# A change to a kernel

A Trainium2 kernel in raw Bass. Each change is traced through the code before it is run; then its result is given, and at the end why.

## The inputs

From the reference program:

~~~python
kernel_name = 'mk_early_fusion_d2_tok_img768_r4_ed4753'
~~~

The reference program's inputs, by name, type and shape:

~~~text
x: float32 [2, 32, 128, 128]
txt: float32 [2, 32, 192]
L0_tok_conv_w: float32 [128, 32, 8, 8]
L0_tok_conv_b: float32 [128]
L0_tok_ln1_g: float32 [2, 128]
L0_tok_ln1_b: float32 [2, 128]
L0_tok_qkv_w: float32 [2, 128, 1536]
L0_tok_out_w: float32 [2, 512, 128]
L0_tok_out_b: float32 [2, 128]
L0_tok_ln2_g: float32 [2, 128]
L0_tok_ln2_b: float32 [2, 128]
L0_tok_ff1_w: float32 [2, 128, 512]
L0_tok_ff1_b: float32 [2, 512]
L0_tok_ff2_w: float32 [2, 512, 128]
L0_tok_ff2_b: float32 [2, 128]
L0_tok_lnf_g: float32 [128]
L0_tok_lnf_b: float32 [128]
L0_tok_head_w: float32 [128, 192]
L0_tok_head_b: float32 [192]
L0_attn_w_qkv: float32 [576, 192]
L0_attn_w_proj: float32 [192, 192]
L0_attn_b_proj: float32 [192]
L0_ffn_norm_w: float32 [192]
L0_ffn_router_w: float32 [8, 192]
L0_ffn_gate_w: float32 [8, 384, 192]
L0_ffn_up_w: float32 [8, 384, 192]
L0_ffn_down_w: float32 [8, 192, 384]
L1_attn_ln1_g: float32 [8, 192]
L1_attn_ln1_b: float32 [8, 192]
L1_attn_qw: float32 [8, 12, 16, 16]
L1_attn_qb: float32 [8, 12, 16]
L1_attn_kw: float32 [8, 12, 16, 16]
L1_attn_kb: float32 [8, 12, 16]
L1_attn_vw: float32 [8, 12, 16, 16]
L1_attn_vb: float32 [8, 12, 16]
L1_attn_ln2_g: float32 [8, 192]
L1_attn_ln2_b: float32 [8, 192]
L1_attn_w1: float32 [8, 768, 192]
L1_attn_b1: float32 [8, 768]
L1_attn_w2: float32 [8, 192, 768]
L1_attn_b2: float32 [8, 192]
L1_ffn_gate_weight: float32 [8, 192]
L1_ffn_w1: float32 [8, 192, 768]
L1_ffn_b1: float32 [8, 768]
L1_ffn_w2: float32 [8, 768, 192]
L1_ffn_b2: float32 [8, 192]
~~~

## The kernel

This version passes the check below. Parts that the changes do not touch are left out, as marked.

~~~python
from contextlib import ExitStack
import numpy as np
import concourse.bass as bass
from concourse import mybir
F32 = mybir.dt.float32
F32R = mybir.dt.float32r
I32 = mybir.dt.int32
ALU = mybir.AluOpType
ACT = mybir.ActivationFunctionType
AX = mybir.AxisListType
B = 2
D = 192
CH = (128, 64)
TILE = 96
NT = 3
TILES = B * NT
TOK = NT * TILE
IMG = 256
TXT = TOK - IMG
DT, T_LAYERS, T_HEADS, T_DH, T_FF = 128, 2, 8, 64, 512
INNER = T_HEADS * T_DH
PATCH_K = 32 * 8 * 8
PK = PATCH_K // 128
PATCH_LOADS = 4
T_ROWS = (TILE, TILE, IMG - 2 * TILE)
IC = INNER // 128
FC = T_FF // 128
HEADS, DH = 12, 16
E1, F1, F1C = 8, 384, 3
LAYERS, MLP, MLPC = 8, 768, 6
GROUPS = HEADS // 2
STACK = 64
SHIFT_ROW = 48
QUADS = 3
E2, H2, H2C = 8, 768, 6
CAPACITY = 2
PICKED = B * TOK * CAPACITY
C_CONVB = 0
C_T = 1
C_T_N = 4 + FC
C_LNF = C_T + T_LAYERS * C_T_N
C_NORMW = C_LNF + 2
C_N = C_NORMW + 2
P_N = 4
M_B1 = 4
M_N = M_B1 + MLPC
def build(nc, a, out, stop=99):
    ctx = ExitStack()
    def sb(name, shape, dt=F32):
        return ctx.enter_context(nc.sbuf_tensor(name, shape, dt))
    def sem(name):
        return ctx.enter_context(nc.semaphore(name))
    with ctx:
        bank = ctx.enter_context(nc.psum_tensor("bank", [128, 8, 512], F32))
# ... lines 55 to 63 left out
        carrier = sb("carrier", [1, 1])
        cols = sb("cols", [128, C_N])
        H = sb("H", [TILE, TILES, D])
        xn = sb("xn", [TILE, TILES, D])
        xT = sb("xT", [128, 2, B, TOK])
        stats = sb("stats", [TILE, TILES, 6])
        mv = sb("mv", [TILE, TILES, 2])
        veps = sb("veps", [TILE, TILES])
        rstd = sb("rstd", [TILE, TILES])
        consts_ready = sem("consts_ready")
        pool_const = sem("pool_const")
        masks_ready = sem("masks_ready")
        cols_in = sem("cols_in")
        link = sem("link")
        var_ready = sem("var_ready")
        rstd_ready = sem("rstd_ready")
        pool_step = sem("pool_step")
        normed = sem("normed")
        turned = sem("turned")
        xT_ready = sem("xT_ready")
        stored = sem("stored")
        NORM_T = 0
        NORM_A = 2 * T_LAYERS + 1
        NORM_M = NORM_A + 1
        NORM_R = NORM_M + 2
        NORM_E = NORM_R + 1
        TURN_A = NORM_A
        def turn_base(n_tok, n_full):
            return n_tok * B + n_full * 2 * B
        n_link = [0]
        def linked(dve, ins):
            n_link[0] += 1
            ins.then_inc(link, 1)
            dve.wait_ge(link, n_link[0])
        def loop_linker(dve, signal, base):
            n = [0]
            def step(ins):
                n[0] += 1
                ins.then_inc(signal, 1)
                dve.wait_ge(signal, base + n[0])
            return step, n
        def norm_stats(dve, step, src, rows, norm, rms=False):
# ... lines 106 to 117 left out
            last.then_inc(var_ready, 1)
        def norm_rstd(pool, norm, eps, n_step):
            pool.wait_ge(var_ready, norm + 1)
            nc.gpsimd.tensor_tensor(veps[:, :], mv[:, :, 1], eps[:, :], ALU.add).then_inc(pool_step, 1)
            pool.wait_ge(pool_step, n_step + 1)
            nc.gpsimd.tensor_tensor(rstd[:, :], veps[:, :], minus_half[:, :], ALU.pow).then_inc(rstd_ready, 1)
        def norm_apply(dve, src, dst, rows, norm):
            dve.wait_ge(rstd_ready, norm + 1)
            for i in range(TILES):
                r = rows[i % NT]
                nc.vector.tensor_scalar(dst(i), src(i), mv[0:r, i, 0:1], rstd[0:r, i:i + 1],
                                        ALU.subtract, ALU.mult).then_inc(normed, 1)
        def turn(pe, src, rows, chunks, signal, base, first=4):
            for b in range(B):
                for c in range(chunks):
                    for j in range(NT):
                        i = b * NT + j
                        r = rows[j]
                        if c == 0:
                            pe.wait_ge(signal, base + i + 1)
                        last = nc.tensor.transpose(bank[0:CH[c], first + b * chunks + c, j * TILE:j * TILE + r],
                                                   src[0:r, i, c * 128:c * 128 + CH[c]], ident[0:r, 0:r])
                    last.then_inc(turned, 1)
# ... lines 141 to 155 left out
        a_w = sb("a_w", [128, 2, 3 * D])
        a_proj_w = sb("a_proj_w", [128, 2, D])
        a_row = sb("a_row", [TILE, D])
        router_w = sb("router_w", [128, 2, E1])
        gate_up_w = sb("gate_up_w", [128, 2, 2 * F1])
# ... lines 161 to 165 left out
        l_qkv_w = sb("l_qkv_w", [128, 2, 3 * 128])
        w1 = sb("w1", [128, 2, MLP])
        w2 = sb("w2", [128, MLPC, D])
        gate2_w = sb("gate2_w", [128, 2, E2])
# ... lines 170 to 172 left out
        def tb(name, shape, dt=F32):
            return stage.enter_context(nc.sbuf_tensor(name, shape, dt))
# ... lines 175 to 183 left out
        X = tb("X", [TILE, TILES, DT])
# ... lines 185 to 226 left out
        def tok_tile(t, i):
            return t[0:T_ROWS[i % NT], i, :]
# ... lines 229 to 357 left out
        def tokenizer_scalar(act):
# ... lines 359 to 362 left out
            for l in range(T_LAYERS):
# ... lines 364 to 387 left out
                for c in range(FC):
                    act.wait_ge(tff1_done, l * FC + c + 1)
                    nc.scalar.activation(tqT[:, c, :, :].rearrange("p b n -> p (b n)"), bank[:, c, :], ACT.Gelu,
                                         bias=cols[:, c0 + 4 + c:c0 + 5 + c]).then_inc(tff1_act, 1)
        def tokenizer_pool(pool):
            for n in range(2 * T_LAYERS + 1):
                norm_rstd(pool, n, eps5, n)
        def tokenizer_vector(dve):
            def step(ins):
                linked(dve, ins)
# ... lines 398 to 405 left out
            for l in range(T_LAYERS):
# ... lines 407 to 418 left out
                for c in range(IC):
                    dve.wait_ge(tkT_done, l * IC + c + 1)
                    nc.vector.tensor_reduce(tk_max[:, c, :], bank[:, 4 + c, :].rearrange("p (b n) -> p b n", b=B),
                                            AX.X, ALU.max, negate=True).then_inc(tk_maxed, 1)
                for i in range(TILES):
                    r = T_ROWS[i % NT]
# ... lines 425 to 472 left out
        def lb(name, shape, dt=F32):
            return later.enter_context(nc.sbuf_tensor(name, shape, dt))
# ... lines 475 to 493 left out
        def rb(name, shape, dt=F32):
            return layer_tensors.enter_context(nc.sbuf_tensor(name, shape, dt))
        R = rb("R", [TILE, TILES, D])
# ... lines 497 to 509 left out
        a_kv_done = sem("a_kv_done")
# ... lines 511 to 519 left out
        def attn_sync(sp):
            sp.dma_start(a_w[:, 0, :], a["a_w"][0:128]).then_inc(a_in, 16)
            sp.dma_start(a_w[0:64, 1, :], a["a_w"][128:D]).then_inc(a_in, 16)
            sp.dma_start(a_proj_w[:, 0, :], a["a_proj_w"][0:128]).then_inc(a_in, 16)
            sp.dma_start(a_proj_w[0:64, 1, :], a["a_proj_w"][128:D]).then_inc(a_in, 16)
            sp.dma_start(a_row[:, :], a["a_row"].to_broadcast([TILE, D])).then_inc(a_in, 16)
        def two_chunks(out_ap, lhs, rhs):
            for c in range(2):
                last = nc.tensor.matmul(out_ap, lhs(c), rhs(c), start=(c == 0), stop=(c == 1))
            return last
        def attn_tensor(pe):
            turn(pe, xn, full, 2, normed, NORM_A * TILES)
            pe.wait_ge(a_in, 80)
            pe.wait_ge(xT_ready, turn_base(TURN_A, 1))
            for m in range(2):
                for b in range(B):
                    last = two_chunks(bank[0:CH[m], 2 * m + b, 0:TOK],
                                      lambda c: a_w[0:CH[c], c, m * 128:m * 128 + CH[m]],
                                      lambda c: xT[0:CH[c], c, b, :])
                last.then_inc(a_q_done, 1)
            for i in range(TILES):
                b, j = divmod(i, NT)
                if i >= 4:
                    pe.wait_ge(a_kv_ready, i - 3)
                two_chunks(bank[0:TILE, 4 + i % 4, 0:2 * D], lambda c: xT[0:CH[c], c, b, j * TILE:(j + 1) * TILE],
                           lambda c: a_w[0:CH[c], c, D:3 * D]).then_inc(a_kv_done, 1)
            for b in range(B):
                for m in range(2):
                    n = CH[m]
                    if b == 0:
                        pe.wait_ge(a_qT_ready, m + 1)
                    else:
                        pe.wait_ge(a_ctx_ready, m + 1)
                    pe.wait_ge(a_kabs_ready, (b + 1) * NT)
                    for j in range(NT):
                        i = b * NT + j
                        nc.tensor.matmul(bank[0:n, m, 0:n], a_kv[:, i, m * 128:m * 128 + n],
                                         a_kv[:, i, D + m * 128:D + m * 128 + n], start=(j == 0), stop=(j == NT - 1))
# ... lines 558 to 561 left out
            for b in range(B):
                for m in range(2):
# ... lines 564 to 567 left out
                    nc.tensor.matmul(bank[0:n, 4 + b * 2 + m, 0:TOK], a_ctx[0:n, b, m, 0:n], a_qT[0:n, m, b, :],
                                     start=True, stop=True).then_inc(a_att_done, 1)
            for i in range(TILES):
                b, j = divmod(i, NT)
# ... lines 572 to 576 left out
        def attn_scalar(act):
# ... lines 578 to 581 left out
            for i in range(TILES):
                act.wait_ge(a_kv_done, i + 1)
                nc.scalar.activation(a_kv[:, i, :], bank[0:TILE, 4 + i % 4, 0:2 * D], ACT.Copy).then_inc(a_kv_ready, 1)
            for b in range(B):
# ... lines 586 to 590 left out
            def step(ins):
                linked(dve, ins)
# ... lines 593 to 635 left out
        def load_gate_up(sp, e):
            sp.dma_start(gate_up_w[:, 0, :], a["gate_up_a"][e]).then_inc(gate_up_in, 16)
            sp.dma_start(gate_up_w[0:64, 1, :], a["gate_up_b"][e]).then_inc(gate_up_in, 16)
        def dyn(t, e):
            return t[bass.ds(e, 1)].squeeze(0)
        def mix_sync(sp):
            sp.dma_start(router_w[:, 0, :], a["router"][0:128]).then_inc(router_in, 16)
            sp.dma_start(router_w[0:64, 1, :], a["router"][128:D]).then_inc(router_in, 16)
            load_gate_up(sp, 0)
            sp.dma_start(down_w[:, :, :], a["down"][0]).then_inc(down_in, 16)
        def mix_sync_loop(sp):
            with sp.Fori(0, E1 - 1) as e:
                sp.wait_ge(up_done, e * F1C + F1C)
                sp.dma_start(gate_up_w[:, 0, :], a["gate_up_a"][bass.ds(e + 1, 1)].rearrange("e p n -> (e p) n")).then_inc(gate_up_in, 16)
                sp.dma_start(gate_up_w[0:64, 1, :], a["gate_up_b"][bass.ds(e + 1, 1)].rearrange("e p n -> (e p) n")).then_inc(gate_up_in, 16)
                sp.wait_ge(down_done, e * TILES + TILES)
                sp.dma_start(down_w[:, :, :], a["down"][bass.ds(e + 1, 1)].rearrange("e p c n -> (e p) c n")).then_inc(down_in, 16)
        def mix_tensor(pe):
            turn(pe, xn, full, 2, normed, (NORM_M + 1) * TILES)
            pe.wait_ge(router_in, 32)
            pe.wait_ge(xT_ready, turn_base(TURN_A, 2))
            for i in range(TILES):
                b, j = divmod(i, NT)
                last = two_chunks(bank[0:TILE, 6, i * E1:(i + 1) * E1], lambda c: xT[0:CH[c], c, b, j * TILE:(j + 1) * TILE],
                                  lambda c: router_w[0:CH[c], c, :])
            last.then_inc(router_done, 1)
            with pe.Fori(0, E1) as e:
                pe.wait_ge(gate_up_in, e * 32 + 32)
                for m in range(F1C):
                    for up, signal in ((0, gate_done), (1, up_done)):
                        u = 2 * m + up
                        if u == 3 or u == 5:
                            pe.wait_ge(silu_done, e * F1C + (u - 3) // 2 + 1)
                        if u == 4:
                            pe.wait_ge(mid_ready, e * F1C + 1)
                        for b in range(B):
                            last = two_chunks(bank[:, 2 * (u % 3) + b, 0:TOK],
                                              lambda c: gate_up_w[0:CH[c], c, up * F1 + m * 128:up * F1 + (m + 1) * 128],
                                              lambda c: xT[0:CH[c], c, b, :])
                        last.then_inc(signal, 1)
                pe.wait_ge(down_in, e * 16 + 16)
                pe.wait_ge(mid_ready, e * F1C + F1C)
                for i in range(TILES):
                    b, j = divmod(i, NT)
                    if i >= 2:
                        pe.wait_ge(m_added, e * TILES + i - 1)
                    for c in range(F1C):
                        last = nc.tensor.matmul(bank[0:TILE, 6 + i % 2, 0:D], hidT[:, c, b, j * TILE:(j + 1) * TILE],
                                                down_w[:, c, :], start=(c == 0), stop=(c == F1C - 1))
                    last.then_inc(down_done, 1)
        def mix_scalar(act):
            act.wait_ge(m_exp_in, 1)
            nc.scalar.activation(m_work[:, :, :], m_work[:, :, :], ACT.Exp).then_inc(m_exp_done, 1)
            with act.Fori(0, E1) as e:
                for m in range(F1C):
                    act.wait_ge(gate_done, e * F1C + m + 1)
                    if m >= 2:
                        act.wait_ge(mid_ready, e * F1C + m - 1)
                    nc.scalar.activation(siluT[:, m % 2, :, :], bank[:, 2 * (2 * m % 3):2 * (2 * m % 3) + 2, 0:TOK],
                                         ACT.Silu).then_inc(silu_done, 1)
        def mix_pool(pool):
            norm_rstd(pool, NORM_M, eps5, NORM_M)
            norm_rstd(pool, NORM_M + 1, eps6, NORM_M + 1)
        def softmax8(dve, step, logits, exp_in, exp_done, out_ap, shape):
            step(nc.vector.tensor_reduce(m_one[:, :], logits, AX.X, ALU.max))
            nc.vector.tensor_tensor(m_work[:, :, :], logits, m_one[:, :].unsqueeze(2).to_broadcast(shape),
                                    ALU.subtract).then_inc(exp_in, 1)
            dve.wait_ge(exp_done, 1)
            step(nc.vector.tensor_reduce(m_one[:, :], m_work[:, :, :], AX.X, ALU.add))
            step(nc.vector.reciprocal(m_two[:, :], m_one[:, :]))
            step(nc.vector.tensor_tensor(m_p[:, :, :], m_work[:, :, :], m_two[:, :].unsqueeze(2).to_broadcast(shape), ALU.mult))
        def mix_vector(dve):
            def step(ins):
                linked(dve, ins)
# ... lines 710 to 721 left out
            def best(src, dst):
                step(nc.vector.tensor_reduce(m_one[:, :], src[:, :, :], AX.X, ALU.max))
                step(nc.vector.tensor_tensor(m_work[:, :, :], src[:, :, :], m_one[:, :].unsqueeze(2).to_broadcast(shape),
                                             ALU.is_equal))
                step(nc.vector.tensor_tensor(m_work[:, :, :], m_work[:, :, :], rank, ALU.mult))
                step(nc.vector.tensor_reduce(m_one[:, :], m_work[:, :, :], AX.X, ALU.max))
                step(nc.vector.tensor_tensor(dst[:, :, :], m_work[:, :, :], m_one[:, :].unsqueeze(2).to_broadcast(shape),
                                             ALU.is_equal))
# ... lines 730 to 734 left out
            with dve.Fori(0, E1) as e:
# ... lines 736 to 741 left out
                for i in range(TILES):
                    dve.wait_ge(down_done, e * TILES + i + 1)
                    nc.vector.scalar_tensor_tensor(H[:, i, :], bank[0:TILE, 6 + i % 2, 0:D],
                                                   m_prob[:, bass.ds(e, 1), i:i + 1].rearrange("p e i -> p (e i)"), H[:, i, :],
                                                   ALU.mult, ALU.add).then_inc(m_added, 1)
            dve.wait_ge(m_added, E1 * TILES)
        def pair(name):
            return [sem(f"{name}{b}") for b in range(B)]
# ... lines 750 to 779 left out
        up_done1 = pair("up_done1")
# ... lines 781 to 785 left out
        ROWS = NT * GROUPS
        SHIFTS = GROUPS // 2
        STEPS = QUADS * NT
        UNITS = 2 * STEPS
        STACKS = 2 * GROUPS
        MERGE_AT, APPLY_AT, UP_AT, DOWN_AT = 1, 4, 6, 13
        VALUES_AT = 1
        SIDE = 6
        class Steps:
            def norm(self, b, n, second): pass
            def apply(self, b, n, second): pass
            def turn(self, b, n, second): pass
            def clear(self, b, n): pass
            def values(self, b, n, j): pass
            def split(self, b, n, j): pass
            def stack(self, b, n, u): pass
            def row(self, b, n, u): pass
            def shift(self, b, n, t): pass
            def scores(self, b, n, k): pass
            def exps(self, b, n, k): pass
            def weigh(self, b, n, k): pass
            def collect(self, b, n, o): pass
            def turn_back(self, b, n, o): pass
            def merge(self, b, n, o): pass
            def up(self, b, n, m): pass
            def down(self, b, n, j): pass
        def project(s, b, n):
            s.norm(b, n, 0)
            s.apply(b, n, 0)
            s.turn(b, n, 0)
            for j in range(NT):
                s.values(b, n, j)
                s.split(b, n, j)
            for u in range(STACKS):
                s.stack(b, n, u)
        def mlp(s, b, n):
            s.turn_back(b, n, QUADS - 1)
            s.merge(b, n, QUADS - 1)
            s.norm(b, n, 1)
            s.apply(b, n, 1)
            s.turn(b, n, 1)
            for m in range(MLPC):
                s.up(b, n, m)
            for j in range(NT):
                s.down(b, n, j)
# ... lines 831 to 880 left out
        def begin(s):
            project(s, 0, 0)
            half(s, 0, 0, None, 0)
        def body(s, n):
            half(s, 1, n, n, n + 1)
            half(s, 0, n + 1, n, n + 1)
        def end(s):
            half(s, 1, LAYERS - 1, LAYERS - 1, None)
            mlp(s, 1, LAYERS - 1)
        def one(name, n):
            t = a[name][bass.ds(n, 1)] if not isinstance(n, int) else a[name][n:n + 1]
            return t.rearrange("e p n -> (e p) n")
        def load_w1(sp, n):
            sp.dma_start(w1[:, 0, :], one("w1_a", n)).then_inc(w1_in, 16)
            sp.dma_start(w1[0:64, 1, :], one("w1_b", n)).then_inc(w1_in, 16)
        def load_w2(sp, n):
            sp.dma_start(w2[:, :, :].rearrange("p c n -> p (c n)"), one("w2", n)).then_inc(w2_in, 16)
        def load_qkv(sp, n):
            sp.dma_start(l_qkv_w[:, 0, :], one("qkv_a", n)).then_inc(l_qkv_in, 16)
            sp.dma_start(l_qkv_w[0:64, 1, 0:3 * CH[1]], one("qkv_b", n)).then_inc(l_qkv_in, 16)
        def load_project_vectors(sp, n):
            sp.dma_start(p_cols[:, :], one("p_cols", n)).then_inc(l_pvec_in, 16)
            sp.dma_start(p_row[:, :], one("p_row", n).to_broadcast([TILE, 3 * D])).then_inc(l_pvec_in, 16)
        def load_mlp_vectors(sp, n):
            sp.dma_start(m_cols[:, :], one("m_cols", n)).then_inc(l_mvec_in, 16)
            sp.dma_start(m_row[:, :], one("m_row", n).to_broadcast([TILE, D])).then_inc(l_mvec_in, 16)
        def layers_sync(sp):
            load_qkv(sp, 0)
            load_project_vectors(sp, 0)
            load_mlp_vectors(sp, 0)
            load_w1(sp, 0)
            load_w2(sp, 0)
        def layers_sync_loop(sp):
            with sp.Fori(0, LAYERS - 1) as n:
# ... lines 915 to 917 left out
                load_project_vectors(sp, n + 1)
                sp.wait_ge(up_done1[1], n * MLPC + MLPC)
                load_w1(sp, n + 1)
                sp.wait_ge(gelu_ready[1], n * MLPC + MLPC)
# ... lines 922 to 925 left out
            n = LAYERS - 1
            sp.wait_ge(up_done1[1], n * MLPC + MLPC)
            load_w1(sp, n + 1)
            sp.wait_ge(down_done1[1], n * NT + NT)
# ... lines 930 to 935 left out
        def layers_tensor(pe):
            class Tensor(Steps):
                def turn(self, b, n, second):
                    pe.wait_ge(l_normed[b], 2 * n + second + 1)
                    for c in range(2):
                        for j in range(NT):
                            last = nc.tensor.transpose(bank[0:CH[c], SIDE + c, j * TILE:(j + 1) * TILE],
                                                       xn[:, b * NT + j, c * 128:c * 128 + CH[c]], ident[0:TILE, 0:TILE])
                        last.then_inc(l_turned[b], 1)
                def values(self, b, n, j):
                    if j == 0:
                        pe.wait_ge(l_qkv_in, n * 32 + 32)
                        pe.wait_ge(l_xT[b], 4 * n + 2)
                    else:
                        pe.wait_ge(qkv_ready[b], n * NT + j)
                    for c in range(2):
                        last = nc.tensor.matmul(bank[0:TILE, SIDE + c, 0:3 * CH[c]], xT[0:CH[c], c, b, j * TILE:(j + 1) * TILE],
                                                l_qkv_w[0:CH[c], c, 0:3 * CH[c]], start=True, stop=True)
                    last.then_inc(qkv_done[b], 1)
                def turn_parts(self, dst, which, g):
                    for j in range(NT):
                        parts = qk_parts[:, which, j, 2 * g:2 * g + 2, :].rearrange("p h r -> p (h r)")
                        last = nc.tensor.matmul(dst[:, j * TILE:(j + 1) * TILE], parts, ident_r[:, :], start=True, stop=True)
                    return last
                def stack(self, b, n, u):
                    g, which = divmod(u, 2)
                    if u == 0:
                        pe.wait_ge(lo_ready[b], n * NT + NT)
                    if g >= 1:
                        pe.wait_ge((q_ready, k_ready)[which][b], n * GROUPS + g)
                    self.turn_parts(bank[:, SIDE + u % 2, 0:TOK], which, g).then_inc(stack_done[b], 1)
                def row(self, b, n, u):
                    g, j = divmod(u, NT)
                    if u == 0:
                        pe.wait_ge(q_ready[b], n * GROUPS + GROUPS)
                        pe.wait_ge(k_ready[b], n * GROUPS + GROUPS)
                    if u >= 2:
                        pe.wait_ge(row_taken[b], n * ROWS + u - 1)
                    for r in range(2):
                        rows = slice(STACK * r, STACK * r + STACK)
                        last = nc.tensor.matmul(bank[0:TILE, 2 * (u % 2) + r, 0:TOK], q_stack[rows, g, b, j * TILE:(j + 1) * TILE],
                                                k_stack[rows, g, b, :], start=True, stop=True)
                    last.then_inc(row_scores[b], 1)
                def shift(self, b, n, t):
                    if t < 2:
                        pe.wait_ge(row_taken[b], n * ROWS + ROWS - 1 + t)
                    else:
                        pe.wait_ge(shift_ready[b], n * SHIFTS + t - 1)
                    for h in range(2):
                        last = self.turn_parts(bank[:, 2 * (t % 2) + h, 0:TOK], 0, 2 * t + h)
                    last.then_inc(shift_done[b], 1)
# ... lines 987 to 1000 left out
                def weigh(self, b, n, k):
                    quad, t = divmod(k, NT)
                    if t == 0 and quad >= 2:
                        pe.wait_ge(o_added[b], n * QUADS + quad - 1)
                    pe.wait_ge(probs_ready[b], n * UNITS + 2 * k + 2)
                    for r in range(4):
                        last = nc.tensor.matmul(bank[32 * r:32 * r + 32, 4 + quad % 2, 0:TOK], v_ext[:, b * NT + t, 4 * quad + r, :],
                                                probs[:, (2 * k + r // 2) % 4, r % 2, :], start=(t == 0), stop=(t == NT - 1))
                    last.then_inc(pv_done[b], 1)
                def turn_back(self, b, n, o):
                    pe.wait_ge(o_copied[b], n * QUADS + o + 1)
                    for j in range(NT):
                        last = nc.tensor.transpose(bank[0:TILE, 4 + o % 2, j * 128:(j + 1) * 128],
                                                   oT[:, o % 2, j * TILE:(j + 1) * TILE], ident[:, :])
                    last.then_inc(o_turned[b], 1)
                def up(self, b, n, m):
                    if m == 0:
                        pe.wait_ge(w1_in, n * 32 + 32)
                        pe.wait_ge(l_xT[b], 4 * n + 4)
                    if m >= 2:
                        pe.wait_ge(gelu_ready[b], n * MLPC + m - 1)
                    two_chunks(bank[:, SIDE + m % 2, 0:TOK], lambda c: w1[0:CH[c], c, m * 128:(m + 1) * 128],
                               lambda c: xT[0:CH[c], c, b, :]).then_inc(up_done1[b], 1)
                def down(self, b, n, j):
                    if j == 0:
                        pe.wait_ge(w2_in, n * 16 + 16)
                        pe.wait_ge(gelu_ready[b], n * MLPC + MLPC)
                    if j == 2:
                        pe.wait_ge(r_ready[b], n * NT + 1)
                    for c in range(MLPC):
                        last = nc.tensor.matmul(bank[0:TILE, SIDE + j % 2, 0:D], hidT[:, c, 0, j * TILE:(j + 1) * TILE], w2[:, c, :],
                                                start=(c == 0), stop=(c == MLPC - 1))
                    last.then_inc(down_done1[b], 1)
            s = Tensor()
            pe.wait_ge(presets, 5)
# ... lines 1036 to 1039 left out
        def layers_scalar(act):
            class Scalar(Steps):
                def clear(self, b, n):
                    act.wait_ge(shift_done[b], n * SHIFTS + SHIFTS)
                def split(self, b, n, j):
                    act.wait_ge(qkv_ready[b], n * NT + j + 1)
                    for which, dst in ((0, qk_parts[:, 0, j, :, 0:32].rearrange("p h (r d) -> p h r d", d=DH)),
                                       (1, qk_parts[:, 1, j, :, :].rearrange("p h (r d) -> p h r d", d=DH)[:, :, 0:3:2, :])):
                        src = qk_sum[:, which, j, :].rearrange("p (h d) -> p h d", d=DH)
                        last = nc.scalar.activation(dst, src.unsqueeze(2).to_broadcast([TILE, HEADS, 2, DH]), ACT.Copy)
                    last.then_inc(hi_ready[b], 1)
                def stack(self, b, n, u):
                    if u % 2 == 0:
                        act.wait_ge(stack_done[b], n * STACKS + u + 1)
                        nc.scalar.activation(q_stack[:, u // 2, b, :], bank[:, SIDE, 0:TOK], ACT.Copy).then_inc(q_ready[b], 1)
                def shift(self, b, n, t):
                    act.wait_ge(shift_done[b], n * SHIFTS + t + 1)
                    nc.scalar.activation(q_stack[:, 2 * t:2 * t + 2, b, :], bank[:, 2 * (t % 2):2 * (t % 2) + 2, 0:TOK],
                                         ACT.Copy).then_inc(shift_ready[b], 1)
                def exps(self, b, n, k):
                    for u in (2 * k, 2 * k + 1):
                        act.wait_ge(scores_done[b], n * UNITS + u + 1)
                        if u >= 4:
                            act.wait_ge(pv_done[b], n * STEPS + (u - 4) // 2 + 1)
                        nc.scalar.activation(probs[:, u % 4, :, :], bank[0:TILE, 2 * (u % 2):2 * (u % 2) + 2, 0:TOK], ACT.Exp,
                                             scale=float(DH) ** -0.5).then_inc(probs_ready[b], 1)
                def up(self, b, n, m):
                    if m == 0:
                        act.wait_ge(l_mvec_in, n * 32 + 32)
                    act.wait_ge(up_done1[b], n * MLPC + m + 1)
                    nc.scalar.activation(hidT[:, m, 0, :], bank[:, SIDE + m % 2, 0:TOK], ACT.Gelu,
                                         bias=m_cols[:, M_B1 + m:M_B1 + m + 1]).then_inc(gelu_ready[b], 1)
# ... lines 1072 to 1075 left out
            end(s)
        def layers_pool(pool):
            class Pool(Steps):
                def norm(self, b, n, second):
                    t = slice(b * NT, (b + 1) * NT)
                    k = 2 * n + second + 1
                    pool.wait_ge(l_var[b], k)
                    nc.gpsimd.tensor_tensor(veps[:, t], mv[:, t, 1], eps5[:, t], ALU.add).then_inc(l_eps[b], 1)
                    pool.wait_ge(l_eps[b], k)
                    nc.gpsimd.tensor_tensor(rstd[:, t], veps[:, t], minus_half[:, t], ALU.pow).then_inc(l_rstd[b], 1)
                def split(self, b, n, j):
                    pool.wait_ge(hi_ready[b], n * NT + j + 1)
                    for which, low in ((0, 2), (1, 1)):
                        view = qk_parts[:, which, j, :, :]
                        last = nc.gpsimd.tensor_tensor(view[:, :, DH * low:DH * (low + 1)],
                                                       qk_sum[:, which, j, :].rearrange("p (h d) -> p h d", d=DH),
                                                       view[:, :, 0:DH].bitcast(F32), ALU.subtract)
                    last.then_inc(lo_ready[b], 1)
# ... lines 1094 to 1099 left out
        def layers_vector(dve):
            class Vector(Steps):
                def norm(self, b, n, second):
                    for i in range(b * NT, (b + 1) * NT):
                        last = nc.vector.bn_stats(stats[:, i, :], R[:, i, :])
                    self.step(last)
                    nc.vector.memset(carrier[:, :], 0.0)
                    for i in range(b * NT, (b + 1) * NT):
                        last = nc.vector.bn_aggr(mv[:, i, :], stats[:, i, :])
                    last.then_inc(l_var[b], 1)
                def apply(self, b, n, second):
                    dve.wait_ge(l_rstd[b], 2 * n + second + 1)
                    for i in range(b * NT, (b + 1) * NT):
                        last = nc.vector.tensor_scalar(xn[:, i, :], R[:, i, :], mv[:, i, 0:1], rstd[:, i:i + 1],
                                                       ALU.subtract, ALU.mult)
                    last.then_inc(l_normed[b], 1)
# ... lines 1116 to 1130 left out
                def clear(self, b, n):
                    dve.wait_ge(shift_done[b], n * SHIFTS + SHIFTS)
                    nc.vector.memset(qk_parts[:, 0, :, :, SHIFT_ROW:SHIFT_ROW + 1].bitcast(F32), 0.0)
                def values(self, b, n, j):
                    dve.wait_ge(qkv_done[b], n * NT + j + 1)
                    for c in range(2):
                        r, h = CH[c], CH[c] // DH
                        src = bank[0:TILE, SIDE + c, 0:3 * r].rearrange("p (w f) -> p w f", w=3)
                        bias = p_row[:, :].rearrange("p (w f) -> p w f", w=3)[:, :, 128 * c:128 * c + r]
                        nc.vector.tensor_tensor(qk_sum[:, :, j, 128 * c:128 * c + r], src[:, 0:2, :], bias[:, 0:2, :], ALU.add)
                        last = nc.vector.tensor_tensor(v_ext[:, b * NT + j, 8 * c:8 * c + h, 0:DH],
                                                       src[:, 2, :].rearrange("p (h d) -> p h d", d=DH),
                                                       bias[:, 2, :].rearrange("p (h d) -> p h d", d=DH), ALU.add)
                    last.then_inc(qkv_ready[b], 1)
                def stack(self, b, n, u):
                    if u % 2 == 1:
                        dve.wait_ge(stack_done[b], n * STACKS + u + 1)
                        nc.vector.tensor_copy(k_stack[:, u // 2, b, :], bank[:, SIDE + 1, 0:TOK]).then_inc(k_ready[b], 1)
                def row(self, b, n, u):
                    g, j = divmod(u, NT)
                    dve.wait_ge(row_scores[b], n * ROWS + u + 1)
                    nc.vector.tensor_reduce(qk_parts[:, 0, j, 2 * g:2 * g + 2, SHIFT_ROW], bank[0:TILE, 2 * (u % 2):2 * (u % 2) + 2, 0:TOK],
                                            AX.X, ALU.max, negate=True).then_inc(row_taken[b], 1)
                def collect(self, b, n, o):
                    dve.wait_ge(pv_done[b], n * STEPS + (o + 1) * NT)
                    nc.vector.tensor_copy(oT[:, o % 2, :], bank[:, 4 + o % 2, 0:TOK]).then_inc(o_copied[b], 1)
                def merge(self, b, n, o):
                    dve.wait_ge(o_turned[b], n * QUADS + o + 1)
                    src = bank[0:TILE, 4 + o % 2, 0:NT * 128].rearrange("p (j h d) -> p j h d", j=NT, d=32)
                    self.step(nc.vector.reciprocal(o_rec[:, :, :], src[:, :, :, DH]))
                    self.step(nc.vector.tensor_tensor(o_tmp[:, :, :, :], src[:, :, :, 0:DH],
                                                      o_rec[:, :, :].unsqueeze(3).to_broadcast([TILE, NT, 4, DH]), ALU.mult))
                    dst = R[:, b * NT:(b + 1) * NT, o * 64:(o + 1) * 64].rearrange("p j (h d) -> p j h d", d=DH)
                    nc.vector.tensor_tensor(dst, dst, o_tmp[:, :, :, :], ALU.add).then_inc(o_added[b], 1)
                    if o == QUADS - 1:
                        dve.wait_ge(o_added[b], n * QUADS + QUADS)
                def down(self, b, n, j):
                    dve.wait_ge(down_done1[b], n * NT + j + 1)
                    if j == 0:
                        dve.wait_ge(r_biased[b], n + 1)
                    nc.vector.tensor_tensor(R[:, b * NT + j, :], R[:, b * NT + j, :], bank[0:TILE, SIDE + j % 2, 0:D],
                                            ALU.add).then_inc(r_ready[b], 1)
                    if j == NT - 1:
                        dve.wait_ge(r_ready[b], n * NT + NT)
            def step(ins):
                linked(dve, ins)
# ... lines 1177 to 1196 left out
        LINKS = 2 * (2 + 2 * QUADS)
        up2_done = sem("up2_done")
        act2_ready = sem("act2_ready")
        down2_done = sem("down2_done")
        def mlp_tensor(pe, e):
            pe.wait_ge(w1_in, (e + LAYERS) * 32 + 32)
            for m in range(MLPC):
                if m == 3:
                    pe.wait_ge(act2_ready, e * MLPC + 1)
                if m >= 4:
                    pe.wait_ge(act2_ready, e * MLPC + m - 3)
                for b in range(B):
                    last = two_chunks(bank[:, 2 * (m % 4) + b, 0:TOK], lambda c: w1[0:CH[c], c, m * 128:(m + 1) * 128],
                                      lambda c: xT[0:CH[c], c, b, :])
                last.then_inc(up2_done, 1)
            pe.wait_ge(w2_in, (e + LAYERS) * 16 + 16)
            pe.wait_ge(act2_ready, e * MLPC + MLPC)
            for i in range(TILES):
                b, j = divmod(i, NT)
                for c in range(MLPC):
                    last = nc.tensor.matmul(bank[0:TILE, 2 + i, 0:D], hidT[:, c, b, j * TILE:(j + 1) * TILE], w2[:, c, :],
                                            start=(c == 0), stop=(c == MLPC - 1))
                last.then_inc(down2_done, 1)
        raw = lb("raw", [TILE, E2, TILES, D])
        s_score = lb("s_score", [TILE, E2, TILES])
        s_mark = lb("s_mark", [TILE, E2, TILES])
# ... lines 1223 to 1248 left out
        BITS = 30
        EARLY = 5
        def mix2_sync(sp):
            sp.dma_start(gate2_w[:, 0, :], a["gate2"][0:128]).then_inc(g_in, 16)
            sp.dma_start(gate2_w[0:64, 1, :], a["gate2"][128:D]).then_inc(g_in, 16)
            sp.dma_start(b2_rows[:, :], a["mix_b2"]).then_inc(g_in, 16)
            sp.dma_start(b1_cols[:, :, :], a["mix_b1"]).then_inc(g_in, 16)
        def mix2_store(sp):
            for b in range(B):
                sp.wait_ge(y_ready, (b + 1) * NT)
                sp.dma_start(out[b].rearrange("(j p) d -> p j d", p=TILE), H[:, b * NT:(b + 1) * NT, :]).then_inc(stored, 16)
            sp.wait_ge(stored, 16 * B)
        def mix2_tensor(pe):
            turn(pe, xn, full, 2, normed, NORM_E * TILES)
            pe.wait_ge(g_in, 64)
            pe.wait_ge(xT_ready, turn_base(TURN_A, 3))
            for i in range(TILES):
                b, j = divmod(i, NT)
                last = two_chunks(bank[0:TILE, 0, i * E2:(i + 1) * E2], lambda c: xT[0:CH[c], c, b, j * TILE:(j + 1) * TILE],
                                  lambda c: gate2_w[0:CH[c], c, :])
            last.then_inc(g_logits, 1)
            pe.wait_ge(g_exp_in, 1)
            def experts(first, end):
                with pe.Fori(first, end) as e:
                    mlp_tensor(pe, e)
                    pe.wait_ge(raw_ready, e * TILES + 4)
            experts(0, EARLY)
            pe.wait_ge(raw_ready, EARLY * TILES)
            pe.wait_ge(ties_marked, 1)
            mark = s_mark[:, :, :].rearrange("p e i -> p (e i)")
            nc.tensor.matmul(bank[0:TILE, 0, 0:E2 * TILES], lower[0:TILE, :], mark, start=True, stop=True)
            nc.tensor.matmul(bank[0:TILE, 1, 0:E2 * TILES], ones[0:TILE, 0:TILE], mark, start=True, stop=True).then_inc(ties_ranked, 1)
            pe.wait_ge(gate_ready, 1)
            for i in range(TILES):
# ... lines 1283 to 1286 left out
            experts(EARLY, E2)
            pe.wait_ge(raw_ready, E2 * TILES)
            for i in range(TILES):
                b, j = divmod(i, NT)
                nc.tensor.matmul(bank[0:TILE, i, 0:D], s_gateT[:, b, j * TILE:(j + 1) * TILE], b2_rows[:, :],
                                 start=True, stop=True).then_inc(bias_done, 1)
        def mix2_scalar(act):
            act.wait_ge(g_exp_in, 1)
            nc.scalar.activation(m_work[:, :, :], m_work[:, :, :], ACT.Exp).then_inc(g_exp_done, 1)
            act.wait_ge(g_in, 64)
            with act.Fori(0, E2) as e:
# ... lines 1298 to 1301 left out
                for i in range(TILES):
                    act.wait_ge(down2_done, e * TILES + i + 1)
                    nc.scalar.activation(raw[:, bass.ds(e, 1), i, :].rearrange("p e d -> p (e d)"), bank[0:TILE, 2 + i, 0:D],
                                         ACT.Copy).then_inc(raw_ready, 1)
        def mix2_pool(pool):
            norm_rstd(pool, NORM_E, eps5, NORM_E)
            for t in range(BITS):
                pool.wait_ge(bits_counted, t + 1)
                nc.gpsimd.partition_all_reduce(s_total[:, :], s_count[:, :], TILE, bass.bass_isa.ReduceOp.add).then_inc(bits_total, 1)
            pool.wait_ge(bits_counted, BITS + 1)
            nc.gpsimd.partition_all_reduce(s_total[:, :], s_count[:, :], TILE, bass.bass_isa.ReduceOp.add).then_inc(bits_total, 1)
        def mix2_vector(dve):
            def step(ins):
                linked(dve, ins)
# ... lines 1316 to 1351 left out
            dve.wait_ge(gate_turned, 1)
            nc.vector.tensor_copy(s_gateT[:, :, :], bank[0:E2, 2:4, 0:TOK]).then_inc(gateT_ready, 1)
            dve.wait_ge(gate_ready, 1)
            with dve.Fori(0, E2) as e:
# ... lines 1356 to 1366 left out
        def dbg(sp):
            for q, v in ((txt_in, 32), (g_in, 64), (router_in, 32), (gate_up_in, 32), (down_in, 16), (a_in, 80), (l_qkv_in, 32), (l_pvec_in, 32), (l_mvec_in, 32), (w1_in, 32), (w2_in, 16)):
                sp.wait_ge(q, v)
            sp.wait_ge({1: h_tok, 2: h_attn, 3: m_added, 4: h_layers}[stop], {1: TILES, 2: TILES, 3: TILES * E1, 4: 1}[stop])
            for b in range(B):
                sp.dma_start(out[b].rearrange("(j p) d -> p j d", p=TILE), H[:, b * NT:(b + 1) * NT, :]).then_inc(stored, 16)
            sp.wait_ge(stored, 16 * B)
        @block.sync
        def _(sp):
            sp.dma_start(cols[:, :], a["cols"]).then_inc(cols_in, 16)
            tokenizer_sync(sp)
            attn_sync(sp)
            mix_sync(sp)
            layers_sync(sp)
            mix2_sync(sp)
            if stop > 2:
                mix_sync_loop(sp)
            if stop > 3:
                layers_sync_loop(sp)
            if stop > 4:
                mix2_store(sp)
            else:
                dbg(sp)
        @block.gpsimd
        def _(pool):
            nc.gpsimd.memset(minus_half[:, :], -0.5)
            nc.gpsimd.memset(eps5[:, :], 1e-5)
            nc.gpsimd.memset(eps6[:, :], 1e-6)
            nc.gpsimd.memset(ident[:, :], 0.0)
            nc.gpsimd.memset(ones[:, :], 1.0)
            nc.gpsimd.memset(lower[:, :], 1.0)
            nc.gpsimd.memset(head64[:, :], float(T_DH) ** -0.5)
            nc.gpsimd.memset(head16[:, :], 1.0).then_inc(pool_const, 1)
            pool.wait_ge(pool_const, 1)
            nc.gpsimd.affine_select(out=ident[:, :], in_=ident[:, :], compare_op=ALU.not_equal, fill=1.0, base=0,
                                    pattern=[[-1, 128]], channel_multiplier=1).then_inc(consts_ready, 4)
            nc.gpsimd.affine_select(out=lower[:, :], in_=lower[:, :], compare_op=ALU.is_gt, fill=0.0, base=0,
                                    pattern=[[1, TILE]], channel_multiplier=-1).then_inc(pool_const, 1)
            n = 2
            for mask, width in ((head64, T_DH), (head16, DH)):
                view = mask[:, :].rearrange("p (h d) -> p h d", d=width)
                nc.gpsimd.affine_select(out=view, in_=view, compare_op=ALU.is_ge, fill=0.0, base=0,
                                        pattern=[[-width, 128 // width], [0, width]], channel_multiplier=1).then_inc(pool_const, 1)
                n += 1
                pool.wait_ge(pool_const, n)
                nc.gpsimd.affine_select(out=view, in_=view, compare_op=ALU.is_ge, fill=0.0, base=width - 1,
                                        pattern=[[width, 128 // width], [0, width]], channel_multiplier=-1).then_inc(pool_const, 1)
                n += 1
                pool.wait_ge(pool_const, n)
            nc.gpsimd.iota(rank8[:, 0, :], pattern=[[-1, E1]], base=E1, channel_multiplier=0,
                           allow_small_or_imprecise_dtypes=True).then_inc(masks_ready, 1)
            tokenizer_pool(pool)
            if stop > 1:
                norm_rstd(pool, NORM_A, eps5, NORM_A)
            if stop > 2:
                mix_pool(pool)
            if stop > 3:
                layers_pool(pool)
            if stop > 4:
                mix2_pool(pool)
        @block.tensor
        def _(pe):
            tokenizer_tensor(pe)
            if stop > 1:
                attn_tensor(pe)
            if stop > 2:
                mix_tensor(pe)
            if stop > 3:
                layers_tensor(pe)
            if stop > 4:
                mix2_tensor(pe)
        @block.scalar
        def _(act):
            tokenizer_scalar(act)
            if stop > 1:
                attn_scalar(act)
            if stop > 2:
                mix_scalar(act)
            if stop > 3:
                layers_scalar(act)
            if stop > 4:
                mix2_scalar(act)
        @block.vector
        def _(dve):
            dve.wait_ge(cols_in, 16)
            dve.wait_ge(masks_ready, 1)
            tokenizer_vector(dve)
            if stop > 1:
                attn_vector(dve)
            if stop > 2:
                mix_vector(dve)
            if stop > 3:
                layers_vector(dve)
            if stop > 4:
                mix2_vector(dve)
# ... lines 1462 to 1512 left out
def kernel(**inputs):
    import concourse.bacc as bacc
    from concourse.bass_utils import run_bass_kernel_spmd
    arrays = layout(inputs)
    nc = bacc.Bacc("TRN2", target_bir_lowering=False, num_devices=1)
    a = {n: nc.dram_tensor("in_" + n, v.shape, mybir.dt.from_np(v.dtype), kind="ExternalInput").ap() for n, v in arrays.items()}
    out = nc.dram_tensor("out", (B, TOK, D), F32, kind="ExternalOutput").ap()
    build(nc, a, out)
    r = run_bass_kernel_spmd(nc, [{"in_" + n: v for n, v in arrays.items()}], core_ids=[0])
    return r.results[0]["out"]
~~~

## The check

Each version is built for the chip and then run in the instruction-level simulator with its race detector on. The run must end, and the outputs must be finite and agree with the reference within bounds. A version can fail by a data race, a semaphore race, a deadlock, NaN or inf, wrong values, a read of memory that it has not written, or a refusal by the build. The simulator fills memory that was never written with NaN and refuses most reads of bytes that still belong to an earlier tile.

## Change 1, to the kernel above

~~~diff
--- before.py
+++ after.py
@@ -73,6 +73,7 @@
         consts_ready = sem("consts_ready")
         pool_const = sem("pool_const")
         masks_ready = sem("masks_ready")
+        padded = sem("padded")
         cols_in = sem("cols_in")
         link = sem("link")
         var_ready = sem("var_ready")
@@ -534,15 +535,15 @@
             for m in range(2):
                 for b in range(B):
                     last = two_chunks(bank[0:CH[m], 2 * m + b, 0:TOK],
-                                      lambda c: a_w[0:CH[c], c, m * 128:m * 128 + CH[m]],
-                                      lambda c: xT[0:CH[c], c, b, :])
+                                      lambda c: a_w[:, c, m * 128:m * 128 + CH[m]],
+                                      lambda c: xT[:, c, b, :])
                 last.then_inc(a_q_done, 1)
             for i in range(TILES):
                 b, j = divmod(i, NT)
                 if i >= 4:
                     pe.wait_ge(a_kv_ready, i - 3)
-                two_chunks(bank[0:TILE, 4 + i % 4, 0:2 * D], lambda c: xT[0:CH[c], c, b, j * TILE:(j + 1) * TILE],
-                           lambda c: a_w[0:CH[c], c, D:3 * D]).then_inc(a_kv_done, 1)
+                two_chunks(bank[0:TILE, 4 + i % 4, 0:2 * D], lambda c: xT[:, c, b, j * TILE:(j + 1) * TILE],
+                           lambda c: a_w[:, c, D:3 * D]).then_inc(a_kv_done, 1)
             for b in range(B):
                 for m in range(2):
                     n = CH[m]
@@ -656,8 +657,8 @@
             pe.wait_ge(xT_ready, turn_base(TURN_A, 2))
             for i in range(TILES):
                 b, j = divmod(i, NT)
-                last = two_chunks(bank[0:TILE, 6, i * E1:(i + 1) * E1], lambda c: xT[0:CH[c], c, b, j * TILE:(j + 1) * TILE],
-                                  lambda c: router_w[0:CH[c], c, :])
+                last = two_chunks(bank[0:TILE, 6, i * E1:(i + 1) * E1], lambda c: xT[:, c, b, j * TILE:(j + 1) * TILE],
+                                  lambda c: router_w[:, c, :])
             last.then_inc(router_done, 1)
             with pe.Fori(0, E1) as e:
                 pe.wait_ge(gate_up_in, e * 32 + 32)
@@ -670,8 +671,8 @@
                             pe.wait_ge(mid_ready, e * F1C + 1)
                         for b in range(B):
                             last = two_chunks(bank[:, 2 * (u % 3) + b, 0:TOK],
-                                              lambda c: gate_up_w[0:CH[c], c, up * F1 + m * 128:up * F1 + (m + 1) * 128],
-                                              lambda c: xT[0:CH[c], c, b, :])
+                                              lambda c: gate_up_w[:, c, up * F1 + m * 128:up * F1 + (m + 1) * 128],
+                                              lambda c: xT[:, c, b, :])
                         last.then_inc(signal, 1)
                 pe.wait_ge(down_in, e * 16 + 16)
                 pe.wait_ge(mid_ready, e * F1C + F1C)
@@ -949,8 +950,8 @@
                     else:
                         pe.wait_ge(qkv_ready[b], n * NT + j)
                     for c in range(2):
-                        last = nc.tensor.matmul(bank[0:TILE, SIDE + c, 0:3 * CH[c]], xT[0:CH[c], c, b, j * TILE:(j + 1) * TILE],
-                                                l_qkv_w[0:CH[c], c, 0:3 * CH[c]], start=True, stop=True)
+                        last = nc.tensor.matmul(bank[0:TILE, SIDE + c, 0:3 * CH[c]], xT[:, c, b, j * TILE:(j + 1) * TILE],
+                                                l_qkv_w[:, c, 0:3 * CH[c]], start=True, stop=True)
                     last.then_inc(qkv_done[b], 1)
                 def turn_parts(self, dst, which, g):
                     for j in range(NT):
@@ -1019,8 +1020,8 @@
                         pe.wait_ge(l_xT[b], 4 * n + 4)
                     if m >= 2:
                         pe.wait_ge(gelu_ready[b], n * MLPC + m - 1)
-                    two_chunks(bank[:, SIDE + m % 2, 0:TOK], lambda c: w1[0:CH[c], c, m * 128:(m + 1) * 128],
-                               lambda c: xT[0:CH[c], c, b, :]).then_inc(up_done1[b], 1)
+                    two_chunks(bank[:, SIDE + m % 2, 0:TOK], lambda c: w1[:, c, m * 128:(m + 1) * 128],
+                               lambda c: xT[:, c, b, :]).then_inc(up_done1[b], 1)
                 def down(self, b, n, j):
                     if j == 0:
                         pe.wait_ge(w2_in, n * 16 + 16)
@@ -1206,8 +1207,8 @@
                 if m >= 4:
                     pe.wait_ge(act2_ready, e * MLPC + m - 3)
                 for b in range(B):
-                    last = two_chunks(bank[:, 2 * (m % 4) + b, 0:TOK], lambda c: w1[0:CH[c], c, m * 128:(m + 1) * 128],
-                                      lambda c: xT[0:CH[c], c, b, :])
+                    last = two_chunks(bank[:, 2 * (m % 4) + b, 0:TOK], lambda c: w1[:, c, m * 128:(m + 1) * 128],
+                                      lambda c: xT[:, c, b, :])
                 last.then_inc(up2_done, 1)
             pe.wait_ge(w2_in, (e + LAYERS) * 16 + 16)
             pe.wait_ge(act2_ready, e * MLPC + MLPC)
@@ -1264,8 +1265,8 @@
             pe.wait_ge(xT_ready, turn_base(TURN_A, 3))
             for i in range(TILES):
                 b, j = divmod(i, NT)
-                last = two_chunks(bank[0:TILE, 0, i * E2:(i + 1) * E2], lambda c: xT[0:CH[c], c, b, j * TILE:(j + 1) * TILE],
-                                  lambda c: gate2_w[0:CH[c], c, :])
+                last = two_chunks(bank[0:TILE, 0, i * E2:(i + 1) * E2], lambda c: xT[:, c, b, j * TILE:(j + 1) * TILE],
+                                  lambda c: gate2_w[:, c, :])
             last.then_inc(g_logits, 1)
             pe.wait_ge(g_exp_in, 1)
             def experts(first, end):
@@ -1389,6 +1390,10 @@
                 dbg(sp)
         @block.gpsimd
         def _(pool):
+            for w in (a_w, router_w, gate_up_w, l_qkv_w, w1, gate2_w):
+                nc.gpsimd.memset(w[64:128, 1, :], 0.0)
+            nc.gpsimd.memset(xT[64:128, 1, :, :], 0.0).then_inc(padded, 1)
+            pool.wait_ge(padded, 1)
             nc.gpsimd.memset(minus_half[:, :], -0.5)
             nc.gpsimd.memset(eps5[:, :], 1e-5)
             nc.gpsimd.memset(eps6[:, :], 1e-6)
~~~

### Trace

1. Hunks in order.
 - A new semaphore `padded` is made beside `masks_ready`.
 - `attn_tensor`: `a_w` and `xT` operands change from `0:CH[c]` to all 128 partitions, in the q matmuls (banks 0 to 3) and the kv matmuls (banks 4 to 7).
 - `mix_tensor`: the same for `router_w` with `xT` (bank 6), and for `gate_up_w` with `xT` (banks 0 to 5).
 - `layers_tensor`: the same for `l_qkv_w` in `values` and `w1` in `up` (banks 6 and 7).
 - `mlp_tensor`: the same for `w1` (banks 0 to 7).
 - `mix2_tensor`: the same for `gate2_w` (bank 0).
 - Pool block: seven memsets at its head, on partitions 64:128 of chunk 1 of six weights and of `xT`, an increment of `padded`, and a wait.

2. Contraction shapes. For c = 0, `CH[0]` is 128, so `0:CH[0]` and `:` name the same partitions. For c = 1, `CH[1]` is 64, so K grows from 64 to 128. Both operands of every changed matmul grow together: `a_w[:, c, ...]` with `xT[:, c, b, :]`, and likewise for the other five weights. Every operand starts at partition 0, before and after, so the row position in the array does not move. The output slices are unchanged: the widest is `0:2 * D` = 384 fp32, inside one 512-wide bank. `start=(c == 0)` and `stop=(c == 1)` in `two_chunks` are untouched. All operands come from `sb` with the default F32, so no dtype pair is mixed by the change.

3. Who writes the newly read bytes? Does every weight read with `:` have a memset? The readers are `a_w`, `router_w`, `gate_up_w`, `l_qkv_w`, `w1`, `gate2_w`, and the list in the loop is `(a_w, router_w, gate_up_w, l_qkv_w, w1, gate2_w)`. All six match. Each is three-dimensional, [128, 2, N], so `w[64:128, 1, :]` covers partitions 64 to 127 of chunk 1 at full width. For `l_qkv_w` the read of chunk 1 is `0:3 * CH[1]` = 0:192 of 384, within the zeroed width. The xT memset covers `[64:128, 1, :, :]`, both b and all 288 tokens. `a_proj_w` keeps its old readers as far as printed and needs no padding.

4. Do the DMAs overlap the memsets? `sp.dma_start(a_w[0:64, 1, :], ...)` writes partitions 0 to 63 of chunk 1, and `a_w[:, 0, :]` writes chunk 0 only. The memset takes partitions 64 to 127 of chunk 1. For `a_w` chunk 0 is bytes 0 to 2303 of a row and chunk 1 is bytes 2304 to 4607, so they are disjoint. `router_w`, `gate_up_w`, `l_qkv_w`, `w1` and `gate2_w` use the same two-part pattern. So the unordered start of SP and Pool touches no common byte.

5. Do later reloads disturb the zeros? `mix_sync_loop` writes `gate_up_w[0:64, 1, :]` for e+1, for e = 0, 3 and 6 alike. `load_w1` writes `w1[0:64, 1, :]` and `load_qkv` writes `l_qkv_w[0:64, 1, 0:192]`, for every n. Nothing printed touches rows 64 and above of chunk 1, so the zeros last through the eight experts and the eight layers. Part of `layers_sync_loop` is left out; the visible load helpers used there keep to these ranges.

6. Who else writes `xT`? The evacuation `turned_out` is left out. The printed transposes write `bank[0:CH[c], ...]`, and `turned`, `xT_ready` and `l_xT` count one step per chunk (`turn_base` uses `n_full * 2 * B`; `l_xT` is awaited at `4 * n + 2`), which fits a per-chunk copy of `CH[c]` rows. The earlier readers took only `xT[0:CH[c], c, ...]`. No printed line writes rows 64 to 127 of chunk 1 except the new memset.

7. Could those bytes be shared with another tensor? `xT` and the six weights are made with `sb`, entered on `ctx`, which lives for the whole build. The tensors that come and go are made by `tb`, `lb` and `rb` on `stage`, `later` and `layer_tensors`. A live `ctx` tensor is not handed to those.

8. Is the PE read ordered after the Pool write? No PE wait on `padded` appears, so the path must be transitive. Pool: seven memsets, the last with `.then_inc(padded, 1)`, then `pool.wait_ge(padded, 1)`. Only the last memset signals; does it cover the six before it? The Trainium skill's GPSIMD page says that each core takes instruction N+1 once it finishes its share of N, and that completion needs all eight cores. So when the seventh completes, every core has done its share of the first six, even though consecutive Pool instructions are no barrier between cores.

9. Next the rest of that path. After the wait, Pool runs its constants, `tokenizer_pool` (norms 0 to 4), and `norm_rstd(pool, NORM_A, ...)` with NORM_A = 5, whose `pow` increments `rstd_ready` to 6. Vector's `norm_apply` does `dve.wait_ge(rstd_ready, norm + 1)` and then increments `normed`. PE's `turn(pe, xn, full, 2, normed, NORM_A * TILES)` waits `base + i + 1` = 31 up to 36 before the transposes. Only after that does PE reach the q matmuls. The Vector call of `norm_apply` for this norm lies in left-out lines, but `normed` at 31 needs it. The chain is Pool, Vector, PE, with a semaphore at each hop. Mix, layers and mix2 reads come later in PE's own stream, and the first visible read of all is the attention one.

10. Is the `xT` memset ordered against Vector or Scalar writes to `xT`? Those, if per chunk, touch rows 0 to 63 of chunk 1 or chunk 0, disjoint from the memset. A wider write for attention would still come after the `rstd_ready` chain of step 9. The tokenizer's own use is unseen, but the Vector block opens with `dve.wait_ge(masks_ready, 1)`, incremented by `iota` after the wait on `padded`.

11. Semaphore and hang check. `padded` has one increment and one wait, value 1, on one engine; nothing clears it. Pool's wait depends on its own memset only, so no cycle forms. The Pool start is later, and the consumers of `ident` and the masks already wait on `consts_ready` and `masks_ready`. One more semaphore joins a set whose total cannot be formed from the printed lines; 256 exist.

12. Values. The added terms are 0.0 from the weight times 0.0 from `xT`, in rows 64 to 127 of chunk 1. Each product is 0, so the sums are unchanged and NaN fill is not reached. The Pool memset on SBUF starting at partition 64 over 64 partitions is an ordinary SBUF write, and no PSUM operand is involved.

13. Weighing. No printed line yields a fault. The riskiest new access is PE's read of `xT[:, 1, b, :]`, rows 64 to 127, without a direct wait on `padded`; it is closed by `pool.wait_ge(padded, 1)` ahead of the `rstd_ready` increments that `normed` depends on. What remains is unseen code that might write `xT` wider. The forecast is a pass.

Verdict before the run: it passes the check (chance of passing: 92 in 100).

### Result

The version passed the check.

## Why change 1 passed

A near version failed with a data race:

~~~text
RaceCondition: Serialization hazard (Pool instruction with Q7 core 0 writing SBUF partitions 64-79 then Pool instruction with Q7 core 4 writing SBUF partitions 64-79): the earlier instruction is Pool instruction #11 and engine Pool is only synchronized with Pool instructions through #4 when the current instruction issues; two Q7 cores both reading, or both writing, the same 16 SBUF partitions at the same time can corrupt data and hang the Pool engine (seen on trn2 hardware). Make the Pool engine wait for the earlier instruction's completion before it issues the current one.
Earlier instruction:
I-235 :  PL Memset out=[dt.float32@gate2_w_set+1032:[[16, 64], [1, 8]]] mode=Const constant=0 
[cut]
~~~

From that version to this one:

~~~diff
--- before.py
+++ after.py
@@ -74,4 +74,5 @@
         pool_const = sem("pool_const")
         masks_ready = sem("masks_ready")
+        padded = sem("padded")
         cols_in = sem("cols_in")
         link = sem("link")
@@ -1390,7 +1391,8 @@
         @block.gpsimd
         def _(pool):
-            nc.gpsimd.memset(xT[64:128, 1, :, :], 0.0)
             for w in (a_w, router_w, gate_up_w, l_qkv_w, w1, gate2_w):
                 nc.gpsimd.memset(w[64:128, 1, :], 0.0)
+            nc.gpsimd.memset(xT[64:128, 1, :, :], 0.0).then_inc(padded, 1)
+            pool.wait_ge(padded, 1)
             nc.gpsimd.memset(minus_half[:, :], -0.5)
             nc.gpsimd.memset(eps5[:, :], 1e-5)
~~~

The easiest place to break is inside the Pool block, where the start partition changes. The seven new memsets start at partition 64; the next, `nc.gpsimd.memset(minus_half[:, :], -0.5)`, starts at 0. Q7 cores are counted from the operand's start partition (settled fact), so core 0 writes partitions 64-79 in the first kind and core 4 writes them in the second. The rule comes from the message: two cores must not both write the same 16 partitions unless the Pool engine waits for the earlier instruction. The Trainium skill's GPSIMD page adds that consecutive Pool instructions are no barrier between cores.

The near version had no wait there. Its message names core 0, then core 4, on 64-79, and the `gate2_w` memset as the earlier instruction. The later one is cut; likely it is the `minus_half` memset.

Here `.then_inc(padded, 1)` on the `xT` memset and `pool.wait_ge(padded, 1)` stand exactly at that switch. The seven memsets before it share one start, so each core keeps its own partitions. An increment on the seventh alone suffices: it completes when all eight cores have done, and each core reaches it only after its share of the first six. The simulator pass does not settle the chip.

The trace in hindsight. The outcome was reached without the deciding cause. Step 8 quoted the right wait and correctly showed that the seventh memset's completion covers the first six, but used it only for the PE read. Step 12 called the partition-64 memset "an ordinary SBUF write" and never set its core map beside that of the following memset.

Step 13 is false in "The riskiest new access is PE's read": the near run fails between Pool instructions on partitions 64-79.

Step 11's "already wait on `consts_ready`" rests on left-out lines; only a `masks_ready` wait is printed. Steps 6 and 10 leave `turned_out` and the tokenizer's use of `xT` open. The pass settles these for the simulated run.

To carry over. When Pool writes at a nonzero start partition are added, compare which Q7 core touches each 16 partitions with the neighbouring Pool instructions, and look for a Pool wait on completion where the start changes.
